# A change to a kernel

A Trainium2 kernel in Tile for eight cores. Each change is traced through the code before it is run; then its result is given, and at the end why.

## The inputs

From the reference program:

~~~python
kernel_name = 'mk_macaron_d1_jaxref_r8_4dd77e'
~~~

The reference program's inputs, by name, type and shape, before any split over the cores:

~~~text
L0_attn_x: bfloat16 [8, 512, 128]
L0_attn_w_q: bfloat16 [128, 128]
L0_attn_w_k: bfloat16 [128, 128]
L0_attn_w_v: bfloat16 [128, 128]
L0_attn_w_o: bfloat16 [128, 128]
L0_attn_rel_emb: bfloat16 [65, 8]
L0_ffn_Wg: bfloat16 [8, 128, 512]
L0_ffn_Wu: bfloat16 [8, 128, 512]
L0_ffn_Wd: bfloat16 [8, 512, 128]
~~~

## The kernel

This version passes the check below.

~~~python
from contextlib import nullcontext
import numpy as np
import ml_dtypes
import concourse.bass as bass
from concourse import mybir
ACT = mybir.ActivationFunctionType
ALU = mybir.AluOpType
BF = mybir.dt.bfloat16
F32 = mybir.dt.float32
I32 = mybir.dt.int32
L, C, H, D, E, F = 512, 128, 16, 8, 8, 512
NB = L // 128
HL = L // 2
def input_shard_spec():
    return {"L0_attn_x": (("core_a", "core_b", "hbm"), None, None)}
def _bf(a):
    return np.ascontiguousarray(a).astype(ml_dtypes.bfloat16)
def _consts():
    p = np.arange(128)
    d, j4, c4, h16 = p % 8, (p // 8) % 4, p // 32, p // 8
    inv = 1.0 / 10000.0 ** (np.arange(0, D, 2) / D)
    iv = inv[d // 2]
    angk = np.arange(L)[None, :] * iv[(p // 4) % 8][:, None]
    trigk = np.stack([np.cos(angk), np.sin(angk)], 1)
    qc = np.arange(128)
    pos = 16 * (qc // 4)[None, :] + 4 * c4[:, None] + (qc % 4)[None, :]
    angq = pos * iv[:, None]
    trigq = np.stack([np.cos(angq), np.sin(angq)], 1)
    trig = np.concatenate([trigq.reshape(128, 256), trigk.reshape(128, 1024)], 1)
    m4 = (j4[:, None] == np.arange(4)[None, :]) * 1.0
    sel = np.zeros((128, 4, 32))
    for c in range(4):
        for q in range(4):
            for dd in range(8):
                sel[32 * c + 8 * q + dd, c, dd] = 1.0
    p36 = np.zeros((128, 128))
    for i in range(4):
        for dd in range(8):
            p36[32 * i + dd, 8 * i + dd] = 1.0
        p36[32 * i + 8, 32 + i] = 1.0
    k, cc, bb, q4 = np.ogrid[0:128, 0:4, 0:8, 0:4]
    caus = (16 * bb + 4 * cc + q4 >= k) * 1.0
    a1 = np.zeros((128, 64))
    for j in range(32):
        a1[32 - j, j] += 1.0
        a1[0, j] -= 1.0
        a1[j + 1, 32 + j] += 1.0
        a1[0, 32 + j] -= 1.0
    same_d = d[:, None] == d[None, :]
    repq = np.stack([same_d & (c4[:, None] == c4[None, :]) & (j4[:, None] == j) for j in range(4)], 1) * 1.0
    cb = np.concatenate([sel.reshape(128, 128), p36, a1, repq.reshape(128, 512), caus.reshape(128, 128)], 1)
    return _bf(np.eye(128)), _bf(cb), m4.astype(np.float32), trig.astype(np.float32)
def kernel(tc, ins, outs):
    nc = tc.nc
    PE, DVE, SC, GP, SP = nc.tensor, nc.vector, nc.scalar, nc.gpsimd, nc.sync
    id_np, cb_np, cf_np, trig_np = _consts()
    id_d = nc.inline_tensor(id_np, name="cst_id")
    cb_d = nc.inline_tensor(cb_np, name="cst_bf")
    cf_d = nc.inline_tensor(cf_np, name="cst_f32")
    trig_d = nc.inline_tensor(trig_np, name="cst_trig")
    x_d = ins["L0_attn_x"]
    out_d = outs[0]
    WR = 272
    d_r = nc.dram_tensor("scr_r", [128 * WR], BF)
    d_t = nc.dram_tensor("scr_t", [128 * 1280], BF)
    d_j = nc.dram_tensor("scr_j", [256], BF)
    with tc.sbuf_pool(name="cst", bufs=1) as cst, tc.sbuf_pool(name="wrk", bufs=1) as wrk, tc.sbuf_pool(name="rot", bufs=3) as rot, tc.psum_pool(name="ps", bufs=1) as ps:
        x0 = cst.tile([128, NB, C], BF, name="x0")
        ident = cst.tile([128, 128], BF, name="ident")
        wg = cst.tile([128, E, F], BF, name="wg")
        wu = cst.tile([128, E, F], BF, name="wu")
        wd = cst.tile([128, E, 4, C], BF, name="wd")
        cb = cst.tile([128, cb_np.shape[1]], BF, name="cb")
        m4 = cst.tile([128, 4], F32, name="m4")
        trig = cst.tile([128, 1280], F32, name="trig")
        wqkvo = cst.tile([128, 4, C], BF, name="wqkvo")
        rel = cst.tile([33, D], BF, name="rel")
        rel0 = cst.tile([128, D], BF, name="rel0")
        zero = cst.tile([128, 1280], BF, name="zero")
        mhalf = cst.tile([128, 2], F32, name="mhalf")
        junk = cst.tile([128, 2], F32, name="junk")
        GP.memset(mhalf[:], -0.5)
        GP.memset(junk[:], 1.0)
        GP.tensor_tensor(junk[:, 0:1], junk[:, 0:1], mhalf[:, 0:1], ALU.pow)
        for hf in range(2):
            SP.dma_start(out=x0[:, 2 * hf:2 * hf + 2], in_=x_d[0, hf * HL:(hf + 1) * HL].rearrange("(p s) c -> p s c", s=2))
        SC.dma_start(out=ident[:], in_=id_d[:, :])
        def ld(eng, t, nm, e0, e1):
            if nm == "Wd":
                eng.dma_start(out=t[:, e0:e1], in_=ins["L0_ffn_Wd"][e0:e1].rearrange("e (p j) c -> p e j c", j=4))
            else:
                eng.dma_start(out=t[:, e0:e1], in_=ins["L0_ffn_" + nm][e0:e1].rearrange("e p f -> p e f"))
        ld(SP, wg, "Wg", 0, 1)
        ld(SC, wu, "Wu", 0, 1)
        ld(SC, wd, "Wd", 0, 1)
        ld(SP, wu, "Wu", 1, 2)
        for e0, e1 in ((1, 2), (2, 4), (4, 6), (6, 8)):
            ld(SP, wg, "Wg", e0, e1)
            if e0 > 1:
                ld(SP, wu, "Wu", e0, e1)
            ld(SP, wd, "Wd", e0, e1)
        SP.dma_start(out=rel[:], in_=ins["L0_attn_rel_emb"][0:33, :])
        for i, n in enumerate("qkvo"):
            SP.dma_start(out=wqkvo[:, i, :], in_=ins[f"L0_attn_w_{n}"][:, :])
        SP.dma_start(out=cb[:], in_=cb_d[:, :])
        SP.dma_start(out=m4[:], in_=cf_d[:, :])
        SP.dma_start(out=rel0[:], in_=ins["L0_attn_rel_emb"][0:1, :].to_broadcast([128, D]))
        SP.dma_start(out=trig[:], in_=trig_d[:, :])
        sel = cb[:, 0:128].rearrange("p (c r) -> p c r", c=4)
        p36, a1 = cb[:, 128:164], cb[:, 256:320]
        repq = cb[:, 320:832].rearrange("p (g m) -> p g m", g=4)
        caus = cb[:, 832:960].rearrange("p (c q) -> p c q", c=4)
        trigq = trig[:, 0:256].rearrange("p (t q) -> p t q", t=2)
        trigk = trig[:, 256:1280].rearrange("p (t l) -> p t l", t=2)
        wT = cst.tile([128, 6, C], BF, name="wT")
        rw = cst.tile([128, WR], BF, name="rw")
        tw = cst.tile([128, 1280], BF, name="tw")
        vs = cst.tile([128, NB, H, 32], BF, name="vs")
        warm = cst.tile([128, 8], F32, name="warm")
        DVE.memset(warm[:], 0.0)
        idle = cst.tile([128, 512], BF, name="idle")
        DVE.memset(idle[:], 0.0)
        SC.activation(warm[:], warm[:], ACT.Silu)
        def s_tile(nm):
            return ps.tile([128, 2, 512], F32, name=nm, tag="s", bufs=3)
        def y_tile(nm, tag, shape=(128, 512)):
            return ps.tile(list(shape), F32, name=nm, tag=tag, bufs=1)
        def ln_stats(xs, hf, nm, eng=DVE):
            st = wrk.tile([128, 2, 6], F32, name=f"st{nm}")
            mv = wrk.tile([128, 2, 2], F32, name=f"mv{nm}")
            hv = wrk.tile([128, 2], F32, name=f"hv{nm}")
            rs = wrk.tile([128, 2], F32, name=f"rs{nm}")
            xh = wrk.tile([128, 2, C], BF, name=f"xh{nm}")
            for b in range(2):
                DVE.bn_stats(out=st[:, b], in_=xs[:, 2 * hf + b])
            for b in range(2):
                DVE.bn_aggr(out=mv[:, b], in_=st[:, b])
            eng.tensor_scalar(hv[:], mv[:, :, 1], 1e-5, None, ALU.add)
            GP.tensor_tensor(rs[:], hv[:], mhalf[:], ALU.pow)
            for b in range(2):
                eng.tensor_scalar(xh[:, b], xs[:, 2 * hf + b], mv[:, b, 0:1], rs[:, b:b + 1], ALU.subtract, ALU.mult)
            return xh
        def ln_transpose(xh, tp, xT, token_order):
            for b in range(2):
                PE.transpose(tp[:, b * 128:(b + 1) * 128], xh[:, b], ident[:])
            if token_order:
                return DVE.tensor_copy(xT.rearrange("c (p s) -> c s p", s=2), tp[:, 0:HL].rearrange("c (s p) -> c s p", s=2))
            return DVE.tensor_copy(xT, tp[:, 0:HL])
        def keep_clock(t, n):
            for _ in range(n):
                PE.matmul(t, lhsT=idle[:, 0:128], rhs=idle[:, 0:t.shape[-1]], start=True, stop=True, skip_group_check=True)
        chains = []
        def tick():
            for g in list(chains):
                if next(g, "end") == "end":
                    chains.remove(g)
        def drain():
            while chains:
                tick()
        def ffn_stream(xT, y, nm, depth=2):
            pend = []
            started = [False, False]
            left = [E * 4 * 2] * 2
            def down(depth):
                if len(pend) <= depth:
                    return
                h, e, js, hs = pend.pop(0)
                for jj, j in enumerate(js):
                    for hi, hf in enumerate(hs):
                        for b in range(2):
                            left[hf] -= 1
                            col = (jj * len(hs) + hi) * HL + b * 128
                            PE.matmul(y[hf][:, b * 128:(b + 1) * 128], lhsT=h[:, col:col + 128], rhs=wd[:, e, j], start=not started[hf], stop=left[hf] < 2, skip_group_check=True)
                            started[hf] = True
            def step(e, js, hs, alt=False):
                p = s_tile("p" + nm)
                for w, t in ((wg, 0), (wu, 1)):
                    for jj, j in enumerate(js):
                        n = len(hs) * HL
                        PE.matmul(p[:, t, jj * n:(jj + 1) * n], lhsT=w[:, e, j:512:4], rhs=xT[:, hs[0] * HL:hs[0] * HL + n], start=jj == 0, stop=True, skip_group_check=True)
                s = rot.tile([128, 512], BF, name="s" + nm, tag="fs", bufs=6)
                h = rot.tile([128, 512], BF, name="h" + nm, tag="fh", bufs=7)
                w = slice(0, len(js) * len(hs) * HL)
                SC.activation(s[:, w], p[:, 0, w], ACT.Silu)
                if alt:
                    u = rot.tile([128, 512], BF, name="u" + nm, tag="fu", bufs=4)
                    SC.copy(out=u[:, w], in_=p[:, 1, w])
                    GP.tensor_tensor(h[:, w], u[:, w], s[:, w], ALU.mult)
                else:
                    DVE.tensor_tensor(h[:, w], p[:, 1, w], s[:, w], ALU.mult)
                pend.append((h, e, js, hs))
                down(depth)
            def flush(keep=0):
                while len(pend) > keep:
                    down(keep)
            return step, flush
        def prep_weights(aux):
            wps = aux[:, 128:384].bitcast(BF).rearrange("p (w c) -> p w c", w=4)
            for i in range(4):
                PE.transpose(wps[:, i], wqkvo[:, i], ident[:])
            DVE.tensor_scalar(wT[:, 0], wps[:, 0], float(D) ** -0.5, None, ALU.mult)
            DVE.tensor_copy(wT[:, 2].rearrange("p (r g) -> p g r", g=4), wps[:, 1].rearrange("p (g r) -> p g r", g=4))
            DVE.tensor_copy(wT[:, 4:6], wps[:, 2:4])
            yield
            for k, g in ((0, 1), (2, 4)):
                src = wT[:, k].rearrange("p (a t g) -> p a t g", t=2, g=g)
                dst = wT[:, k + 1].rearrange("p (a t g) -> p a t g", t=2, g=g)
                GP.tensor_scalar(dst[:, :, 0], src[:, :, 1], -1.0, None, ALU.mult)
                GP.tensor_copy(dst[:, :, 1], src[:, :, 0])
            GP.memset(zero[:], 0.0)
            SP.dma_start(out=d_r[:].rearrange("(p f) -> p f", p=128), in_=zero[:, 0:WR])
            SP.dma_start(out=d_t[:].rearrange("(p f) -> p f", p=128), in_=zero[:])
            GP.memset(vs[:], 0.0)
            GP.memset(vs[:, :, :, D:D + 1], 1.0)
            yield
            relrep = wrk.tile([33, 16, D], BF, name="relrep")
            GP.tensor_copy(relrep[:], rel[:].unsqueeze(1).to_broadcast([33, 16, D]))
            PE.matmul(aux[:, 384:416], lhsT=relrep[:].rearrange("p a b -> p (a b)"), rhs=a1[0:33, 32:64], start=True, stop=True)
            PE.matmul(aux[0:32, 416:424], lhsT=a1[0:33, 0:32], rhs=rel[:], start=True, stop=True)
            xr = wrk.tile([128, 32], BF, name="xr")
            DVE.tensor_copy(xr[:], aux[:, 384:416])
            xj = wrk.tile([32, D], BF, name="xj")
            DVE.tensor_copy(xj[:], aux[0:32, 416:424])
            SP.dma_start(out=d_j[:].rearrange("(j d) -> j d", d=D), in_=xj[:])
            SP.dma_start(out=bass.AP(d_r, 113, [[8 * WR + 1, 16], [WR, 8], [1, 32]]), in_=xr[:])
            SP.dma_start(out=bass.AP(d_t, 0, [[1288, 128], [1, 256]]), in_=bass.AP(d_j, 0, [[0, 128], [1, 256]]))
            SP.dma_start(out=rw[:], in_=d_r[:].rearrange("(p f) -> p f", p=128))
            SP.dma_start(out=tw[:], in_=d_t[:].rearrange("(p f) -> p f", p=128))
            yield
        qbd = [cst.tile([128, 4, 4, 64], BF, name=f"qbd{i}") for i in range(2)]
        qb4 = [cst.tile([128, 4, 4, 64], BF, name=f"qb4{i}") for i in range(2)]
        ktr = cst.tile([128, 4, L], BF, name="ktr")
        x1 = cst.tile([128, NB, C], F32, name="x1")
        x2 = cst.tile([128, NB, C], F32, name="x2")
        xTa = [cst.tile([128, HL], BF, name=f"xTa{i}") for i in range(2)]
        xTc = cst.tile([128, L], BF, name="xTc")
        last = {}
        def prep_attn(hf, tpb, pvb, pkb=None):
            t0 = hf * HL
            with tc.high_priority():
                xh = ln_stats(x1, hf, f"n{hf}", DVE if hf else GP)
            for _ in range(1 if hf else 7):
                yield
            def idle(n):
                for _ in range(0 if hf else n):
                    yield
            with tc.high_priority():
                ln_transpose(xh, tpb(), xTa[hf][:], True)
            yield
            xT = xTa[hf]
            xc = xT[:].rearrange("p (n c q) -> p c n q", c=4, q=4)
            pq = s_tile("pq")
            pk = pkb if hf else pq[:, 1]
            for t in range(2):
                for g in range(4):
                    for c in range(4):
                        PE.matmul(pq[32 * c:32 * c + 32, 0, (t * 4 + g) * 64:(t * 4 + g + 1) * 64], lhsT=wT[:, t, 32 * g:32 * g + 32], rhs=xc[:, c], start=t == 0 and g == 0, stop=True, skip_group_check=True)
            for t in range(2):
                PE.matmul(pk[:, t * HL:(t + 1) * HL], lhsT=wT[:, 2 + t], rhs=xT[:], start=t == 0, stop=True, skip_group_check=True)
            if hf:
                yield
            kr = rot.tile([128, 2, HL], F32, name="kr", tag="kr", bufs=2)
            SC.copy(out=kr[:], in_=pk.rearrange("p (t l) -> p t l", t=2))
            kT = rot.tile([128, HL], BF, name="kT", tag="kT", bufs=2)
            GP.tensor_tensor(kr[:], kr[:], trigk[:, :, t0:t0 + HL], ALU.mult)
            GP.tensor_tensor(kT[:], kr[:, 0], kr[:, 1], ALU.add)
            for c in range(4):
                SP.dma_start(out=ktr[32 * c:32 * c + 32, :, t0:t0 + HL], in_=kT[:])
            urgent = tc.high_priority
            with urgent():
                tq = rot.tile([128, 2, 4, 64], F32, name="tq", tag="tk", bufs=2)
                for t in range(2):
                    DVE.tensor_tensor(tq[:, t], pq[:, 0, t * 256:(t + 1) * 256].rearrange("p (g q) -> p g q", g=4), trigq[:, t, hf * 64:hf * 64 + 64].unsqueeze(1).to_broadcast([128, 4, 64]), ALU.mult)
                qc = rot.tile([128, 4, 64], BF, name="qc", tag="qc", bufs=2)
                DVE.tensor_tensor(qc[:], tq[:, 0], tq[:, 1], ALU.add)
                for j in range(4):
                    last[hf] = DVE.tensor_scalar(qbd[hf][:, j], qc[:], m4[:, j:j + 1], None, ALU.mult)
            yield
            yield from idle(2)
            pb = s_tile("pb")
            for j in range(4):
                PE.matmul(pb[:, j // 2, (j % 2) * 256:(j % 2 + 1) * 256], lhsT=repq[:, j], rhs=qc[:].rearrange("p g q -> p (g q)"), start=j % 2 == 0, stop=True, skip_group_check=True)
            with urgent():
                DVE.tensor_tensor(
                    qb4[hf][:].rearrange("p j g (n q) -> p (j g n) q", q=4),
                    pb[:].rearrange("p a (m q) -> p (a m) q", q=4),
                    m4[:].unsqueeze(1).to_broadcast([128, 256, 4]),
                    ALU.mult,
                )
            yield
            pv = pvb()
            for b in range(2):
                PE.matmul(pv[:, b * 128:(b + 1) * 128], lhsT=xT[:, b * 128:(b + 1) * 128], rhs=wT[:, 4], start=b == 0, stop=True, skip_group_check=True)
            for b in range(2):
                DVE.tensor_tensor(vs[:, 2 * hf + b, :, 0:D], pv[:, b * 128:(b + 1) * 128].rearrange("p (h d) -> p h d", d=D), rel0[:].unsqueeze(1).to_broadcast([128, H, D]), ALU.add)
            yield
        def block_cols(qb, kb):
            return range(8) if kb == qb else (range(2) if kb == qb - 1 else ())
        def scores(qb, kb, St=None, between=lambda: None):
            St = St or [s_tile("S"), s_tile("S")]
            score_sums(qb, kb, St)
            return exps(St, between)
        def exps(St, between):
            pt = rot.tile([128, 4, H, 32], BF, name="pt", tag="pt", bufs=6)
            for pr in range(2):
                pc = pt[:, 2 * pr:2 * pr + 2]
                SC.activation(pc.rearrange("p c h q -> p c (h q)"), St[pr][:], ACT.Exp)
                if pr == 0:
                    between()
            return pt
        def mask(qb, pt):
            for pr in range(2):
                pc = pt[:, 2 * pr:2 * pr + 2]
                (DVE if pr or qb % 2 else GP).tensor_tensor(pc, pc, caus[:, 2 * pr:2 * pr + 2].unsqueeze(2).to_broadcast([128, 2, H, 32]), ALU.mult)
        def score_sums(qb, kb, St):
            hf, w = qb // 2, (qb % 2) * 32
            bs = block_cols(qb, kb)
            Sv = [St[c // 2][:, c % 2].rearrange("p (g j q) -> p g j q", g=4, j=4) for c in range(4)]
            for g in range(4):
                for c in range(4):
                    r = slice(32 * c, 32 * c + 32)
                    PE.matmul(Sv[c][:, g], lhsT=ktr[r, g, kb * 128:kb * 128 + 128], rhs=qbd[hf][r, :, g, w:w + 32], start=g == 0, stop=g == 3 and not bs, skip_group_check=True)
            for b in bs:
                c0 = (144 if kb == qb else 16) - 16 * b
                for c in range(4):
                    r = slice(32 * c, 32 * c + 32)
                    PE.matmul(Sv[c][:, :, :, 4 * b:4 * b + 4], lhsT=rw[r, c0:c0 + 128], rhs=qb4[hf][r, :, :, w + 4 * b:w + 4 * b + 4].rearrange("p j g q -> p g j q"), start=False, stop=b == bs[-1], skip_group_check=True)
        class Query:
            def __init__(self, qb, ctx=None, rb=None):
                self.qb = qb
                self.ctx = y_tile("ctx", "c", (128, 4, 128)) if ctx is None else ctx
                self.rb = rb
                self.rstart = [True] * 4
            def values(self, kb, pt):
                ctx = self.ctx
                for g in range(4):
                    for i in range(4):
                        h = 4 * g + i
                        PE.matmul(ctx[32 * i:32 * i + 32, g].rearrange("p (b c q) -> p c b q", c=4, q=4), lhsT=vs[:, kb, h], rhs=pt[:, :, h].rearrange("p c (b q) -> p c b q", q=4), start=kb == 0 and g == 0, stop=False, skip_group_check=True)
            def relative(self, kb, pt):
                qb = self.qb
                bs = block_cols(qb, kb)
                if bs and self.rb is None:
                    self.rb = y_tile("rb", "r", (128, 8, H, 4))
                for m in range(len(bs) * 4):
                    b, c = m // 4, m % 4
                    t0 = (4 * m + (0 if kb == qb else 128)) * D
                    PE.matmul(self.rb[32 * c:32 * c + 32, b], lhsT=tw[:, t0:t0 + 32], rhs=pt[:, c, :, 4 * b:4 * b + 4], start=self.rstart[c], stop=kb == qb, skip_group_check=True)
                    self.rstart[c] = False
            def finish(self):
                qb, ctx, rb = self.qb, self.ctx, self.rb
                mm = rot.tile([128, 8, H, 4], BF, name="mm", tag="mm", bufs=2)
                urgent = tc.high_priority if qb < 3 else nullcontext
                with urgent():
                    self.diag = DVE.tensor_tensor(mm[:].rearrange("p b h q -> p (b h) q"), rb[:].rearrange("p b h q -> p (b h) q"), m4[:].unsqueeze(1).to_broadcast([128, 128, 4]), ALU.mult)
                yield
                for c in range(4):
                    for i in range(4):
                        PE.matmul(
                            ctx[32 * i:32 * i + 32].rearrange("p g (b c q) -> p g b c q", c=4, q=4)[:, :, :, c, :],
                            lhsT=sel[:, c],
                            rhs=mm[:].rearrange("p b (g i) q -> p i g b q", i=4)[:, i],
                            start=False, stop=c == 3, skip_group_check=True,
                        )
                cs = rot.tile([128, 512], BF, name="cs", tag="cs", bufs=3)
                with urgent():
                    DVE.tensor_copy(cs[:], ctx[:].rearrange("p g q -> p (g q)"))
                done[qb] = cs
        done = {}
        safe = cst.tile([128, 2, 8, 4], BF, name="safe")
        verdict = cst.tile([1, 1], I32, name="verdict")
        yo = [cst.tile([128, HL + 16 * (1 - hf)], BF, name=f"yo{hf}") for hf in range(2)]
        GP.memset(yo[0][:, HL:], 0.0)
        countf = cst.tile([1, 1], F32, name="countf")
        ones = cst.tile([128, 1], BF, name="ones")
        DVE.memset(ones[:], 1.0)
        def project(hf, la=None, tp=None):
            def idle(n):
                for _ in range(n if hf else 0):
                    yield
            guard = la is None
            if guard:
                la = ps.tile([128, 512], F32, name="la", tag="r", bufs=1)
            lv = la[:, 0:288].rearrange("p (k g m) -> p k g m", k=2, g=4)
            for k in range(2):
                for g in range(4):
                    PE.matmul(lv[:, k, g], lhsT=done[2 * hf + k][:, 128 * g:128 * g + 128], rhs=p36, start=k == 0 and g == 0, stop=True, skip_group_check=True)
            with tc.high_priority():
                rl = rot.tile([128, 8, 4], F32, name="rl", tag="rl", bufs=2)
                DVE.reciprocal(rl[:], la[:, 0:288].rearrange("p (k m) -> p k m", m=36)[:, :, 32:36])
                cn = rot.tile([128, 2, C], BF, name="cn", tag="cn", bufs=2)
                DVE.tensor_tensor(cn[:].rearrange("p k (g i d) -> p (k g) i d", g=4, i=4), la[:, 0:288].rearrange("p (k m) -> p k m", m=36)[:, :, 0:32].rearrange("p k (i d) -> p k i d", i=4), rl[:].unsqueeze(3).to_broadcast([128, 8, 4, D]), ALU.mult)
            lsum = la[:, 0:288].rearrange("p (k m) -> p k m", m=36)[:, :, 32:36]
            if guard:
                low = rot.tile([128, 8, 4], F32, name="low", tag="low", bufs=2)
                DVE.tensor_scalar(low[:], lsum, 1e-25, None, ALU.is_ge)
                DVE.scalar_tensor_tensor(safe[:, hf], lsum, 1e25, low[:], ALU.is_le, ALU.mult)
            yield
            yield from idle(2)
            lt = la[:, 288:416].bitcast(BF)
            for k in range(2):
                PE.transpose(lt[:, 128 * k:128 * k + 128], cn[:, k], ident[:])
            ct = rot.tile([128, 2, 128], BF, name="ct", tag="ct", bufs=2)
            with tc.high_priority():
                DVE.tensor_copy(ct[:].rearrange("p s j -> p j s"), lt.rearrange("p (j s) -> p j s", s=2))
            yield
            yield from idle(1)
            for s2 in range(2):
                PE.matmul(la[:, s2 * C:(s2 + 1) * C], lhsT=ct[:, s2], rhs=wT[:, 5], start=s2 == 0, stop=True, skip_group_check=True)
            with tc.high_priority():
                DVE.tensor_tensor(x2[:, 2 * hf:2 * hf + 2].rearrange("p s c -> p (s c)"), la[:, 0:2 * C], x1[:, 2 * hf:2 * hf + 2].rearrange("p s c -> p (s c)"), ALU.add)
            with tc.high_priority():
                xh = ln_stats(x2, hf, f"c{hf}")
            yield
            if hf and guard:
                PE.matmul(la[0:1, 416:480], lhsT=ones[:], rhs=safe[:].rearrange("p a b c -> p (a b c)"), start=False, stop=True, skip_group_check=True)
                DVE.tensor_reduce(out=countf[:], in_=la[0:1, 416:480], op=ALU.add, axis=mybir.AxisListType.X)
                DVE.tensor_scalar(yo[0][0:1, HL:HL + 1], countf[:], 64.0 * 128, None, ALU.is_ge)
            for _ in range(2 + 3 * hf):
                yield
            if guard:
                tp = ps.tile([128, 512], BF, name="tpc", tag="s" if hf == 0 else "r", bufs=3 if hf == 0 else 1)
            with tc.high_priority():
                ln_transpose(xh, tp, xTc[:, hf * HL:(hf + 1) * HL], False)
        def attention_with_max():
            T0, T1, T2 = [s_tile("X") for _ in range(3)]
            tr = T2[:].rearrange("p a m -> p (a m)").bitcast(BF).rearrange("p (m k) -> p m k", k=128)
            bias = wrk.tile([128, 4, 32], F32, name="xbias")
            DVE.tensor_scalar(bias[:], caus, -1.0, 1e30, ALU.add, ALU.mult)
            for qb in range(NB):
                top = wrk.tile([128, 16], F32, name="xtop")
                for kb in range(qb + 1):
                    score_sums(qb, kb, [T0, T1])
                    for pr, t in enumerate((T0, T1)):
                        sb = rot.tile([128, 2, 512], BF, name="xsb", tag="xsb", bufs=2)
                        masked_sums(sb, t, bias, pr, kb == qb)
                        for c in range(2):
                            for m in range(4):
                                PE.transpose(tr[:, (2 * pr + c) * 4 + m], sb[:, c, m * 128:(m + 1) * 128], ident[:])
                    new = top if kb == 0 else wrk.tile([128, 16], F32, name="xnew")
                    DVE.tensor_reduce(out=new[:], in_=tr, op=ALU.max, axis=mybir.AxisListType.X)
                    if kb:
                        DVE.tensor_tensor(top[:], top[:], new[:], ALU.max)
                neg = wrk.tile([128, 16, 128], BF, name="xneg")
                DVE.tensor_scalar(neg[:], top[:].unsqueeze(2).to_broadcast([128, 16, 128]), -1.0, None, ALU.mult)
                Q = Query(qb, T2[:, 0].rearrange("p (g q) -> p g q", g=4), T2[:, 1].rearrange("p (b h q) -> p b h q", b=8, q=4))
                for kb in range(qb + 1):
                    score_sums(qb, kb, [T0, T1])
                    pt = rot.tile([128, 4, H, 32], BF, name="pt", tag="pt", bufs=6)
                    for pr, t in enumerate((T0, T1)):
                        for c in range(2):
                            for m in range(4):
                                PE.matmul(t[:, c, m * 128:(m + 1) * 128], lhsT=neg[:, (2 * pr + c) * 4 + m], rhs=ident[:], start=False, stop=m == 3, skip_group_check=True)
                        src = t
                        if kb == qb:
                            src = rot.tile([128, 2, 512], F32, name="xsf", tag="xsf", bufs=2)
                            masked_sums(src, t, bias, pr, True)
                        SC.activation(pt[:, 2 * pr:2 * pr + 2].rearrange("p c h q -> p c (h q)"), src[:], ACT.Exp)
                    Q.values(kb, pt)
                    Q.relative(kb, pt)
                for _ in Q.finish():
                    pass
                if qb % 2:
                    for _ in project(qb // 2, T2[:, 0], T2[:, 1].bitcast(BF)):
                        pass
        def masked_sums(out, t, bias, pr, diag):
            if diag:
                DVE.tensor_tensor(out[:].rearrange("p c (h q) -> p c h q", q=32), t[:].rearrange("p c (h q) -> p c h q", q=32), bias[:, 2 * pr:2 * pr + 2].unsqueeze(2).to_broadcast([128, 2, H, 32]), ALU.add)
            else:
                DVE.tensor_copy(out[:], t[:])
        def collect(hf, yo):
            every = cst.tile([128, 8, yo.shape[1]], BF, name=f"every{hf}")
            with tc.collective(replica_groups=[list(range(8))], shared_outs=[every[:]], sems=1) as cc:
                (recv,) = cc.sems
                cc.remote_dma_broadcast_einops(every[:], yo[:], remote_sem=recv, repeat="R p f -> S p R f")
                cc.wait_inc(recv, 16, acquire=[every[:]])
            for i in range(2):
                eng = (SP, SC if hf else SP)[i]
                eng.dma_start(out=out_d[4 * i:4 * i + 4, hf * HL:(hf + 1) * HL].rearrange("r (p s) c -> p r (s c)", s=2), in_=every[:, 4 * i:4 * i + 4, 0:HL])
            return every
        with tc.manual_schedule(engines={mybir.EngineType.Activation, mybir.EngineType.PE}):
            xT1 = cst.tile([128, L], BF, name="xT1")
            keep_clock(s_tile("warmup")[:, 0], 9)
            with tc.high_priority():
                xh = ln_stats(x0, 0, "a0")
                tp = ps.tile([128, 512], BF, name="tp1", tag="s", bufs=3)
                ln_transpose(xh, tp, xT1[:, 0:HL], False)
            aux = y_tile("aux", "r")
            y = [y_tile("y10", "c"), None]
            step, flush = ffn_stream(xT1, y, "a", 3)
            def evict(hf, dst, src):
                DVE.scalar_tensor_tensor(dst, y[hf][:, 0:HL], 0.5, src[:, 2 * hf:2 * hf + 2].rearrange("p b c -> p (b c)"), ALU.mult, ALU.add)
            def evict1(hf):
                evict(hf, x1[:, 2 * hf:2 * hf + 2].rearrange("p b c -> p (b c)"), x0)
            seq = [(e, j) for e in range(8) for j in range(0, 4, 2)]
            for n, (e, j) in enumerate(seq):
                if n == 11:
                    chains.append(prep_weights(aux))
                step(e, [j, j + 1], [0])
                tick()
                if n == 1:
                    xh = ln_stats(x0, 1, "a1", GP)
                if n == 7:
                    ln_transpose(xh, aux[:, 0:128].bitcast(BF), xT1[:, HL:L], False)
            y[1] = y_tile("y11", "r")
            for n, (e, j) in enumerate(seq):
                step(e, [j, j + 1], [1], alt=n in (0, 7, 10, 12))
                if n == 2:
                    evict1(0)
                    chains.append(prep_attn(0, lambda: y[0][:, HL:512].bitcast(BF), lambda: y[0][:, 0:HL]))
                if n >= 2:
                    tick()
            drain()
            units = [(0, 0), (1, 0), (1, 1), (2, 0), (2, 1), (3, 0), (3, 1), (2, 2), (3, 2), (3, 3)]
            qs, T, pts = {}, {}, []
            def S(n, fill=0, **k):
                St = [s_tile("S"), s_tile("S")]
                keep_clock(St[0][:, 0], fill)
                pts.append(scores(*units[n], St, **k))
                if units[n][0] == units[n][1] and n != 2:
                    mask(units[n][0], pts[n])
            def CV(n):
                qb, kb = units[n]
                if kb == 0:
                    qs[qb] = Query(qb)
                qs[qb].values(kb, pts[n])
            def CR(n):
                qb, kb = units[n]
                qs[qb].relative(kb, pts[n])
                if kb == qb:
                    T[qb] = qs[qb].finish()
                    next(T[qb])
            def CC(n):
                CV(n)
                CR(n)
            def adv(g):
                next(g, None)
            flush(1)
            S(0)
            flush()
            with tc.high_priority():
                evict1(1)
            yb = y[1]
            P = prep_attn(1, lambda: yb[:, HL:512].bitcast(BF), lambda: s_tile("pv")[:, 0], yb[:])
            adv(P)
            keep_clock(yb[:, HL:512], 4)
            S(1)
            keep_clock(yb[:, HL:512], 3)
            adv(P)
            St = [s_tile("S"), s_tile("S")]
            score_sums(*units[2], St)
            adv(P)
            pts.append(exps(St, lambda: adv(P)))
            CV(0)
            adv(P)
            S(3)
            CR(0)
            with tc.issue_after(qs[0].diag.ins):
                mask(1, pts[2])
            S(4)
            adv(T[0])
            S(5)
            CC(1)
            CC(2)
            adv(P)
            S(6)
            adv(T[1])
            J = project(0)
            S(7)
            adv(J)
            CV(3)
            CV(4)
            adv(J)
            S(8)
            adv(J)
            CR(4)
            CR(7)
            CV(7)
            S(9)
            adv(J)
            adv(J)
            adv(J)
            step, flush = ffn_stream(xTc, y, "b", 4)
            for hf in range(2):
                if hf == 1:
                    drain()
                    y[1] = y_tile("y21", "r")
                for n, (e, j) in enumerate(seq):
                    for js in ([[j, j + 1]] if hf == 0 or n < 15 else [[j], [j + 1]]):
                        step(e, js, [hf], alt=hf == 0 and n in (3, 5, 7, 9))
                    if hf == 0 and n == 0:
                        adv(T[2])
                    if hf == 0 and n == 1:
                        CV(5)
                        CV(6)
                        CC(8)
                    if hf == 0 and n == 2:
                        CC(9)
                    if hf == 0 and n == 3:
                        adv(T[3])
                        y[0] = y_tile("y20", "c")
                        chains.append(project(1))
                    if hf or n > 4:
                        tick()
                    if hf == 1 and n == 5:
                        evict(0, yo[0][:, 0:HL], x2)
                        every = collect(0, yo[0])
                        DVE.tensor_reduce(out=verdict[:], in_=every[0:1, :, HL:HL + 1].rearrange("p r o -> p (r o)"), op=ALU.min, axis=mybir.AxisListType.X)
            flush()
            evict(1, yo[1][:], x2)
        collect(1, yo[1])
        all_safe = nc.values_load(verdict[:], skip_runtime_bounds_check_because="a 0/1 flag", min_val=0, max_val=1)
        with tc.If(all_safe < 1):
            attention_with_max()
            for hf in range(2):
                y[hf] = y_tile(f"y3{hf}", "cr"[hf])
            step, flush = ffn_stream(xTc, y, "d")
            for hf in range(2):
                for e, j in seq:
                    step(e, [j, j + 1], [hf])
            flush()
            for hf in range(2):
                evict(hf, yo[hf][:, 0:HL], x2)
                collect(hf, yo[hf])
~~~

## The check

Each version is built for the chip and then run in the instruction-level simulator with its race detector on. The run must end, and the outputs must be finite and agree with the reference within bounds. A version can fail by a data race, a semaphore race, a deadlock, NaN or inf, wrong values, a read of memory that it has not written, or a refusal by the build. The simulator fills memory that was never written with NaN and refuses most reads of bytes that still belong to an earlier tile. Tile gives a tile its slot at its first write; tiles of one tag take their slots in the order in which the code first writes them, while other ready work may be reordered; a deadlock over slots is found when the kernel is built. The race detector takes semaphore waits and drains, with what follows from them, as order. Queue order serves between TensorE's matmuls and transposes, except in the row-tile case below; on another engine it does not order a compute instruction's write after an earlier compute instruction's read, whatever the distance. It also counts as data races, when nothing orders them, two engines on one PSUM bank and 32-partition quadrant, reads included; two matmuls from different row tiles of one tiling mode into one bank and quadrant; and two Pool instructions in which different Q7 cores both read or both write the same 16 partitions, the cores being counted from each operand's start partition. A wait on an engine's compute instruction covers its earlier compute instructions. Most reads of SBUF or PSUM bytes last written under another tensor's name are refused, padding included.

## Change 1, to the kernel above

~~~diff
--- before.py
+++ after.py
@@ -135,7 +135,7 @@
                 DVE.bn_stats(out=st[:, b], in_=xs[:, 2 * hf + b])
             for b in range(2):
                 DVE.bn_aggr(out=mv[:, b], in_=st[:, b])
-            eng.tensor_scalar(hv[:], mv[:, :, 1], 1e-5, None, ALU.add)
+            last[nm] = eng.tensor_scalar(hv[:], mv[:, :, 1], 1e-5, None, ALU.add)
             GP.tensor_tensor(rs[:], hv[:], mhalf[:], ALU.pow)
             for b in range(2):
                 eng.tensor_scalar(xh[:, b], xs[:, 2 * hf + b], mv[:, b, 0:1], rs[:, b:b + 1], ALU.subtract, ALU.mult)
@@ -150,6 +150,7 @@
             for _ in range(n):
                 PE.matmul(t, lhsT=idle[:, 0:128], rhs=idle[:, 0:t.shape[-1]], start=True, stop=True, skip_group_check=True)
         chains = []
+        last = {}
         def tick():
             for g in list(chains):
                 if next(g, "end") == "end":
@@ -234,7 +235,6 @@
         x2 = cst.tile([128, NB, C], F32, name="x2")
         xTa = [cst.tile([128, HL], BF, name=f"xTa{i}") for i in range(2)]
         xTc = cst.tile([128, L], BF, name="xTc")
-        last = {}
         def prep_attn(hf, tpb, pvb, pkb=None):
             t0 = hf * HL
             with tc.high_priority():
@@ -248,6 +248,12 @@
                 ln_transpose(xh, tpb(), xTa[hf][:], True)
             yield
             xT = xTa[hf]
+            def values(pv):
+                for b in range(2):
+                    PE.matmul(pv[:, b * 128:(b + 1) * 128], lhsT=xT[:, b * 128:(b + 1) * 128], rhs=wT[:, 4], start=b == 0, stop=True, skip_group_check=True)
+                for b in range(2):
+                    with urgent() if hf else nullcontext():
+                        DVE.tensor_tensor(vs[:, 2 * hf + b, :, 0:D], pv[:, b * 128:(b + 1) * 128].rearrange("p (h d) -> p h d", d=D), rel0[:].unsqueeze(1).to_broadcast([128, H, D]), ALU.add)
             xc = xT[:].rearrange("p (n c q) -> p c n q", c=4, q=4)
             pq = s_tile("pq")
             pk = pkb if hf else pq[:, 1]
@@ -280,6 +286,8 @@
             pb = s_tile("pb")
             for j in range(4):
                 PE.matmul(pb[:, j // 2, (j % 2) * 256:(j % 2 + 1) * 256], lhsT=repq[:, j], rhs=qc[:].rearrange("p g q -> p (g q)"), start=j % 2 == 0, stop=True, skip_group_check=True)
+            if hf:
+                values(pk)
             with urgent():
                 DVE.tensor_tensor(
                     qb4[hf][:].rearrange("p j g (n q) -> p (j g n) q", q=4),
@@ -288,11 +296,8 @@
                     ALU.mult,
                 )
             yield
-            pv = pvb()
-            for b in range(2):
-                PE.matmul(pv[:, b * 128:(b + 1) * 128], lhsT=xT[:, b * 128:(b + 1) * 128], rhs=wT[:, 4], start=b == 0, stop=True, skip_group_check=True)
-            for b in range(2):
-                DVE.tensor_tensor(vs[:, 2 * hf + b, :, 0:D], pv[:, b * 128:(b + 1) * 128].rearrange("p (h d) -> p h d", d=D), rel0[:].unsqueeze(1).to_broadcast([128, H, D]), ALU.add)
+            if not hf:
+                values(pvb())
             yield
         def block_cols(qb, kb):
             return range(8) if kb == qb else (range(2) if kb == qb - 1 else ())
@@ -390,11 +395,10 @@
                 DVE.reciprocal(rl[:], la[:, 0:288].rearrange("p (k m) -> p k m", m=36)[:, :, 32:36])
                 cn = rot.tile([128, 2, C], BF, name="cn", tag="cn", bufs=2)
                 DVE.tensor_tensor(cn[:].rearrange("p k (g i d) -> p (k g) i d", g=4, i=4), la[:, 0:288].rearrange("p (k m) -> p k m", m=36)[:, :, 0:32].rearrange("p k (i d) -> p k i d", i=4), rl[:].unsqueeze(3).to_broadcast([128, 8, 4, D]), ALU.mult)
-            lsum = la[:, 0:288].rearrange("p (k m) -> p k m", m=36)[:, :, 32:36]
             if guard:
                 low = rot.tile([128, 8, 4], F32, name="low", tag="low", bufs=2)
-                DVE.tensor_scalar(low[:], lsum, 1e-25, None, ALU.is_ge)
-                DVE.scalar_tensor_tensor(safe[:, hf], lsum, 1e25, low[:], ALU.is_le, ALU.mult)
+                DVE.tensor_scalar(low[:], rl[:], 1e-25, None, ALU.is_ge)
+                DVE.scalar_tensor_tensor(safe[:, hf], rl[:], 1e25, low[:], ALU.is_le, ALU.mult)
             yield
             yield from idle(2)
             lt = la[:, 288:416].bitcast(BF)
@@ -499,7 +503,8 @@
                 step(e, [j, j + 1], [0])
                 tick()
                 if n == 1:
-                    xh = ln_stats(x0, 1, "a1", GP)
+                    with tc.issue_after(last["a0"].ins):
+                        xh = ln_stats(x0, 1, "a1", GP)
                 if n == 7:
                     ln_transpose(xh, aux[:, 0:128].bitcast(BF), xT1[:, HL:L], False)
             y[1] = y_tile("y11", "r")
@@ -535,13 +540,16 @@
                 CR(n)
             def adv(g):
                 next(g, None)
+            def fill(qb, n):
+                for _ in range(n):
+                    PE.matmul(qs[qb].ctx[:].rearrange("p g q -> p (g q)"), lhsT=idle[:, 0:128], rhs=idle[:], start=False, stop=False, skip_group_check=True)
             flush(1)
             S(0)
             flush()
             with tc.high_priority():
                 evict1(1)
             yb = y[1]
-            P = prep_attn(1, lambda: yb[:, HL:512].bitcast(BF), lambda: s_tile("pv")[:, 0], yb[:])
+            P = prep_attn(1, lambda: yb[:, HL:512].bitcast(BF), None, yb[:])
             adv(P)
             keep_clock(yb[:, HL:512], 4)
             S(1)
@@ -555,23 +563,29 @@
             adv(P)
             S(3)
             CR(0)
+            fill(0, 1)
             with tc.issue_after(qs[0].diag.ins):
                 mask(1, pts[2])
             S(4)
             adv(T[0])
             S(5)
             CC(1)
-            CC(2)
+            fill(1, 1)
+            CV(2)
+            S(6)
+            CR(2)
             adv(P)
-            S(6)
+            fill(1, 1)
             adv(T[1])
             J = project(0)
             S(7)
             adv(J)
             CV(3)
+            fill(2, 1)
             CV(4)
+            S(8)
             adv(J)
-            S(8)
+            fill(2, 1)
             adv(J)
             CR(4)
             CR(7)
~~~

### Trace

1. Hunks in order.
 - `ln_stats` keeps its variance-add instruction in `last[nm]`. No memory change.
 - `last = {}` moves up beside `chains`.
 - A local `values(pv)` is added in `prep_attn`: two matmuls into `pv` and two adds into `vs`.
 - For hf=1, `values(pk)` runs after the `pb` matmuls, so V goes to `yb` (tag r) instead of a fourth-step s tile. For hf=0 it stays at `pvb()`.
 - The guard in `project` reads `rl` instead of `lsum`.
 - The second `ln_stats` on `x0` goes under `tc.issue_after(last["a0"].ins)`.
 - `fill(qb, n)` is added: a zero matmul into `ctx` (tag c).
 - The third argument of `prep_attn(1, ...)` becomes `None`.
 - Four `fill` calls are added, `S(6)` moves between `CV(2)` and `CR(2)`, and `S(8)` moves one `adv(J)` earlier.

2. Names. `last` is bound before the first `ln_stats` call (the "a0" call inside `manual_schedule`), so the closure resolves. The old keys `last[0]` and `last[1]` do not meet the string keys. `urgent` is assigned in `prep_attn` before either call of `values`. The local generators named `idle` live inside `prep_attn` and `project`; `fill` sits in the kernel body and sees the tile `idle`. The parameter `fill=0` of `S` shadows the function only inside `S`, where the integer is wanted. `lsum` has no remaining use.

3. `issue_after`. "a0" ran with `eng=DVE`, so the anchor is a VectorE instruction. Only the `bn_stats` and `bn_aggr` of "a1" are on that engine; its other operations are on GP. The edges run from later instructions to an earlier one, whose inputs are only `x0` and the "a0" statistics. Can it cycle? Nothing in "a0" needs "a1", so no.

4. P advances, hf=1.
 - adv 1: `ln_stats`, stops at the single yield. `keep_clock` writes `yb[:, 256:512]`, twice around `S(1)`.
 - adv 2: transposes into `yb[:, HL:512]` and the copy to `xTa[1]`.
 - adv 3: `pq`, and K sums into `yb[:, 0:512]`.
 - adv 4, inside `exps`: `SC.copy(out=kr[:], in_=pk...)`, then rotation and `qbd`.
 - adv 5, after `CV(0)`: `pb`, now `values(pk)`, then `qb4`.
 - adv 6: only a yield.
 `pvb` being `None` is never called for hf=1.

5. Does V overwrite K before `kr` is copied? The copy is traced in adv 4, the V matmuls in adv 5, both on one tile `yb`. Tile records the write-after-read and PE waits for ScalarE. Does ScalarE at that point wait for PE work behind those matmuls? Its queue holds exp on `St[0]`, the `kr` copy, exp on `St[1]`; all their sources were computed by PE earlier. No cycle.

6. Bits in `yb`. Matmul b=0 has `start=True`, K=128, M=128, columns 0:128. The Trainium skill's PSUM page says this clears the written bits of the whole bank over the written quadrants. Matmul b=1 has `start=False` on columns 128:256, whose bits are therefore clear, so it overwrites. V is right, with no K remnant. The adds read `yb[:, 0:256]`, all just written under the name of `y11`.

7. Tag r has one slot. The order of first writes is `aux`, `y11`, `rb` of query 0, and so on. `rb` is first written in `CR(0)`, after adv 5 and `S(3)`. Was the last access of `yb` pushed past it? It is the two `vs` adds in adv 5. They need the V matmuls (earlier on PE) and `rel0`, and `CR(0)` waits for them. adv 6 comes after `CR(0)` but now touches nothing. Had V remained in adv 6 while using `yb`, its matmuls would have stood behind those of `CR(0)` on PE, whose `rb` waits for that slot: a deadlock; the move to adv 5 closes that.

8. `vs`. The adds write key blocks 2 and 3, columns 0:8. The zero and one memsets are in `prep_weights`, long before, and first reads of kb=2 are `CV(7)`. `CV(0)` reads only kb=0. hf=0 keeps its order, still through `y[0][:, 0:HL]`.

9. `fill`. Output `ctx` flattened to [128, 512] fp32 is one bank; lhsT is `idle[:, 0:128]`, rhs `idle[:]`, both zeros from `DVE.memset(idle[:], 0.0)`. With `start=False` it adds where bits are set, overwrites where clear. Could a clear bit wipe or an unwritten word give NaN?
 - `fill(0,1)`: `CV(0)` ran four g by four i, each writing 128 columns on quadrant i, with `start` only at g=0. All 4×128 columns in four quadrants end written with bits set. Zero is added.
 - `fill(1,1)` first: after `CC(1)`, unit (1,0), kb=0, same full cover. Second: after `CR(2)`, before `adv(T[1])`, so before the `cs` copy.
 - `fill(2,1)`: after `CV(3)`, unit (2,0), and after `CV(4)`; query 2 is finished only by `adv(T[2])` in the later stream.
 No fill follows its query's `cs` copy. All of these matmuls contract over 128 partitions, so no pair uses different row tiles.

10. Tag c: `Query(1)` comes at `CC(1)`, after `adv(T[0])`; `Query(2)` at `CV(3)`, after `adv(T[1])`. The fills sit inside those lifetimes.

11. Moved `S(6)`. `pts` still grows as 0,1,2,...,9. Tag pt has six slots: pt 6 takes that of pt 0, last read by `CR(0)`, earlier. pt 7 takes pt 1's (`CC(1)` done), pt 8 takes pt 2's (`CR(2)` done before `S(8)`), pt 9 takes pt 3's (`CV(3)` done; unit (2,0) has no relative columns). ScalarE never waits on PE work behind what PE waits for.

12. s slots, three. `S(6)` takes two after `S(5)`'s exps, which precede it on ScalarE. `pb` is released by the `qb4` multiply. The `pv` tile is gone, which only relaxes the rotation. `tpc` is still first written at the last `adv(J)`, after `S(9)`.

13. J count before `CR(4)`: old, one after `S(7)`, one after `CV(4)`, one after `S(8)`, three in all. New: after `S(7)`, after `S(8)`, after the second `fill(2,1)`, again three. The third does the last PSUM access to `la` (the `x2` add), so `rb` of query 2 can take tag r in `CR(4)`. Closes.

14. Guard on `rl`. Shapes [128, 8, 4] agree with `low` and `safe[:, hf]`. With rl = 1/l, `rl >= 1e-25` means l at most 1e25 and `rl <= 1e25` means l at least 1e-25: the same window up to rounding at its ends. l=0 gives an infinite rl and 0; l infinite gives rl 0 and 0. The reciprocal is written before it is read, as `cn` needs it too. The verdict count is unchanged for ordinary sums.

15. Weighing. No fault was met. The riskiest new access is V in `yb`, between the `kr` copy and the first write of `rb` on the same slot; it is closed by `values(pk)` standing in the step before `CR(0)`, with `start=b == 0` resetting the bank. The second riskiest is the zero add into `ctx`, closed by the full cover of `CV` at kb=0. The forecast is that the version passes.

Verdict before the run: it passes the check (chance of passing: 88 in 100).

### Result

The version passed the check.

## Why change 1 passed

A near version deadlocked:

~~~text
concourse.bass_interp.DeadlockException: Deadlock detected!
Tile rb_1382 (needed by I-1383, InstMatmult from kernel.py::353) is waiting for a slot of tag 'r' of pool 'ps' (bufs=1); all of that tag's slots are held by la_1299.
If the tiles on a line above must be live at the same time, raise bufs= for their tag or give some of them another tag.
Core 0, ins I-1384, InstMatmult from kernel.py::353 deadlocked waiting for instruction I-1383, InstMatmult from kernel.py::353 to start in instruction I-1384
Core 0, ins I-1385, InstMatmult from kernel.py::353 deadlocked waiting for instruction I-1383, InstMatmult from kernel.py::353 to start in instruction I-1385
[cut]
~~~

From that version to this one:

~~~diff
--- before.py
+++ after.py
@@ -586,9 +586,9 @@
             S(8)
             adv(J)
+            fill(2, 1)
+            adv(J)
             CR(4)
-            adv(J)
             CR(7)
             CV(7)
-            fill(2, 1)
             S(9)
             adv(J)
~~~

The easiest place to break was the single slot of tag `r` (`bufs=1`). `la` of `project(0)` takes it after `S(7)`, and `CR(4)`, unit (2, 1), makes query 2's `rb` under the same tag.

`la` is last touched in the third `adv(J)`: the output matmuls with `rhs=wT[:, 5]`, then the add into `x2`. TensorE is under `manual_schedule`, so its instructions keep code order. The third `adv(J)` must therefore stand before `CR(4)`. The passing version has one `adv(J)` after `S(7)`, one after `S(8)` and one after the second `fill(2, 1)`, all three ahead of `CR(4)`.

The near version had only two before `CR(4)`. Its `rb` matmul waited for the slot of `la`, while the output matmuls that would let `la` go stood behind it on the same engine. The message gives the wait: tile `rb_1382` waits for a slot of tag `r`, held by `la_1299`. It does not name the calls, but the code leaves only query 2's `rb` and `project(0)`'s `la`: `project(1)` makes its `la` after every `rb` of tag `r`, and query 2's `rb` is the first one after the `la` of `project(0)`. The hunk also moves a `fill(2, 1)`, which writes `ctx` under tag `c` and takes no `r` slot; that move alone was not run.

The deciding rule comes from the code's `bufs=1` and from the check's slot rule, confirmed by the message.

On a chip. No chip run of this version is shown, and a pass in the simulator leaves that open.

The trace in hindsight. The forecast was right. Step 13 decided it: it counted three `adv(J)` calls ahead of `CR(4)` and named the `x2` add as the last PSUM access to `la`, which is the order the near version broke.

Step 1 is false in one count: "Four `fill` calls are added". The diff adds five: `fill(0, 1)` once, `fill(1, 1)` twice, `fill(2, 1)` twice, and step 9 treats all five. Its "fourth-step s tile" is wrong too: before the change the V matmuls for hf=1 ran in the sixth `adv(P)`, after `CC(2)`. Recounted, the six `adv(P)` steps, the `pt` slot reuse and the three `s` slots hold.

Step 15 ranked V in `yb` as the riskiest access and left out the `la` slot, although step 13 had closed it. The pass settles, for the simulator, that V in `yb` and the zero adds into `ctx` do no harm there.

To carry over. When calls of a generator and relative-position matmuls are reordered on a manually scheduled engine, count the generator steps up to the last access of its one-slot PSUM tile. Those of them whose work on that engine would let the tile go must all stand before that engine's first write of the next tile of that tag.
